# A change to a kernel

A Trainium2 kernel in Tile for eight cores. Each change is traced through the code before it is run; then its result is given, and at the end why.

## The inputs

From the reference program:

~~~python
kernel_name = 'mk_adj_resnorm_d2_adj_r2_1bdeec'
~~~

The reference program's inputs, by name, type and shape, before any split over the cores:

~~~text
x: bfloat16 [32, 256, 128]
adj: bfloat16 [32, 256, 256]
L0_gnn_w_se: bfloat16 [3, 128]
L0_gnn_b_se: bfloat16 [3]
L0_gnn_conv1_w: bfloat16 [128, 128, 1]
L0_gnn_bn1_g: bfloat16 [128]
L0_gnn_bn1_b: bfloat16 [128]
L0_gnn_bn1_m: bfloat16 [128]
L0_gnn_bn1_v: bfloat16 [128]
L0_gnn_conv2_w: bfloat16 [128, 128, 17]
L0_gnn_bn2_g: bfloat16 [128]
L0_gnn_bn2_b: bfloat16 [128]
L0_gnn_bn2_m: bfloat16 [128]
L0_gnn_bn2_v: bfloat16 [128]
L0_gnn_w_msg: bfloat16 [128, 128]
L0_gnn_b_msg: bfloat16 [128]
L0_gnn_w_ih: bfloat16 [384, 256]
L0_gnn_b_ih: bfloat16 [384]
L0_gnn_w_hh: bfloat16 [384, 128]
L0_gnn_b_hh: bfloat16 [384]
L1_gnn_eps: bfloat16 [1]
L1_gnn_W1: bfloat16 [128, 256]
L1_gnn_b1: bfloat16 [256]
L1_gnn_W2: bfloat16 [256, 128]
L1_gnn_b2: bfloat16 [128]
~~~

## The kernel

This version passes the check below.

~~~python
import numpy as np
import concourse.bass as bass
import concourse.tile as tile
from concourse import mybir
from concourse.libnrt import PhysicalAddress
from concourse.replica_groups import get_dma_mask_from_physical, logical_to_physical_core_id
BF = mybir.dt.bfloat16
F32 = mybir.dt.float32
AF = mybir.ActivationFunctionType
OP = mybir.AluOpType
EPS = 1e-5
NB = 4
P = 128
NT = 9
def input_shard_spec():
    eight = ("core_a", "core_b", "hbm")
    return {"x": (eight, None, None), "adj": (eight, None, None)}
def _dist_masks():
    rows = {
        0: (1, 0, 0, 0, 2, 0, 0, 0),
        1: (0, 1, 0, 0, 0, 0, 0, -1),
        2: (0, 1, -1, 0, 0, 0, 0, -1),
        3: (0, 0, 0, 1, 0, -1, 0, 0),
        4: (0, 0, 0, 1, 0, -1, 1, 0),
    }
    m = np.zeros((P, 8), np.float32)
    for p in range(P):
        m[p] = rows.get((p % 32) // 3, 0)
    return m
def kernel(tc: tile.TileContext, ins: dict, outs: list) -> None:
    nc = tc.nc
    pe, act, dve, pool, sp = nc.tensor, nc.scalar, nc.vector, nc.gpsimd, nc.sync
    out = outs[0][:]
    ins = {k: v[:] for k, v in ins.items()}
    E_ = mybir.EngineType
    with (
        tc.sbuf_pool(name="sb", bufs=1) as sb,
        tc.sbuf_pool(name="wk", bufs=4) as wk,
        tc.psum_pool(name="ps", bufs=8) as ps,
        tc.manual_schedule(engines={E_.PE, E_.Activation, E_.DVE, E_.Pool}),
    ):
        def bank(dt=F32):
            return ps.tile([P, 512 if dt == F32 else 1024], dt, name="bank", tag="bank")
        x_nat = sb.tile([P, NB, 2, P], BF, name="x_nat")
        adj_nat = sb.tile([P, NB, 2, 256], BF, name="adj_nat")
        c2_nat = sb.tile([P, P, 17], BF, name="c2_nat")
        c1_nat = sb.tile([P, P], BF, name="c1_nat")
        wmsg_nat = sb.tile([P, P], BF, name="wmsg_nat")
        wih_nat = sb.tile([P, 3, 256], BF, name="wih_nat")
        whh_nat = sb.tile([P, 3, P], BF, name="whh_nat")
        w1 = sb.tile([P, 256], BF, name="w1")
        w2 = sb.tile([P, 2, P], BF, name="w2")
        wse_nat = sb.tile([3, P], BF, name="wse_nat")
        vec_vg = sb.tile([4, P], BF, name="vec_vg")
        vec_mb = [sb.tile([2, P], BF, name=f"vec_mb{i}") for i in range(2)]
        vec_b = sb.tile([8, P], BF, name="vec_b")
        bmsg = sb.tile([1, P], BF, name="bmsg")
        b2 = sb.tile([1, P], BF, name="b2")
        eps_bc = sb.tile([P, 1], BF, name="eps_bc")
        masks = sb.tile([P, 8], F32, name="masks")
        masks_dram = nc.inline_tensor(_dist_masks(), name="dist_masks")
        every = sb.tile([P, NB, 8, 256], BF, name="every")
        outt = sb.tile([P, NB, 2, P], BF, name="outt")
        xv = ins["x"].rearrange("b (p j) d -> p b j d", j=2)
        av = ins["adj"].rearrange("b (p j) m -> p b j m", j=2)
        bn = lambda i, n: ins[f"L0_gnn_bn{i}_{n}"].unsqueeze(0)
        sp.dma_start(out=x_nat[:, 0:2], in_=xv[:, 0:2])
        sp.dma_start(out=x_nat[:, 2:4], in_=xv[:, 2:4])
        sp.dma_start(out=c1_nat[:], in_=ins["L0_gnn_conv1_w"].rearrange("o i k -> o (i k)"))
        sp.dma_start(out=vec_mb[0][0:1, :], in_=bn(1, "m"))
        sp.dma_start(out=vec_mb[0][1:2, :], in_=bn(1, "b"))
        sp.dma_start(out=wse_nat[:], in_=ins["L0_gnn_w_se"])
        sp.dma_start(out=c2_nat[:], in_=ins["L0_gnn_conv2_w"])
        sp.dma_start(out=masks[:], in_=masks_dram[:, :])
        sp.dma_start(out=adj_nat[:, 0:2], in_=av[:, 0:2])
        sp.dma_start(out=adj_nat[:, 2:4], in_=av[:, 2:4])
        sp.dma_start(out=wmsg_nat[:], in_=ins["L0_gnn_w_msg"])
        sp.dma_start(out=bmsg[:], in_=ins["L0_gnn_b_msg"].unsqueeze(0))
        sp.dma_start(out=wih_nat[:], in_=ins["L0_gnn_w_ih"].rearrange("(g p) c -> p g c", p=P))
        sp.dma_start(out=whh_nat[:], in_=ins["L0_gnn_w_hh"].rearrange("(g p) c -> p g c", p=P))
        sp.dma_start(out=w1[:], in_=ins["L1_gnn_W1"])
        sp.dma_start(out=w2[:], in_=ins["L1_gnn_W2"].rearrange("(k p) d -> p k d", p=P))
        sp.dma_start(out=b2[:], in_=ins["L1_gnn_b2"].unsqueeze(0))
        sp.dma_start(out=eps_bc[:], in_=ins["L1_gnn_eps"].unsqueeze(0).partition_broadcast(P))
        zeros = sb.tile([P, 512], BF, name="zeros")
        ident_f = sb.tile([P, P], F32, name="ident_f")
        ident = sb.tile([P, P], BF, name="ident")
        cent2 = sb.tile([P, P], BF, name="cent2")
        cent = sb.tile([P, P], BF, name="cent")
        centm = sb.tile([P, P], BF, name="centm")
        ones = sb.tile([1, P], BF, name="ones")
        mhalf = sb.tile([P, 8], F32, name="mhalf")
        root_eps = sb.tile([P, 1], F32, name="root_eps")
        hpad = sb.tile([P, 3, NB, 136], BF, name="hpad")
        wse_rep = sb.tile([P, 32], BF, name="wse_rep")
        pool.memset(ident_f[:], 0.0)
        pool.dma_start(out=vec_vg[0:1, :], in_=bn(1, "v"))
        pool.affine_select(
            out=ident_f[:], in_=ident_f[:], compare_op=OP.not_equal, fill=1.0, base=0,
            pattern=[[-1, P]], channel_multiplier=1,
        )
        pool.dma_start(out=vec_vg[1:2, :], in_=bn(2, "v"))
        pool.dma_start(out=vec_vg[2:3, :], in_=bn(1, "g"))
        pool.dma_start(out=vec_vg[3:4, :], in_=bn(2, "g"))
        pool.dma_start(out=vec_b[0:3, :], in_=ins["L0_gnn_b_ih"].rearrange("(g p) -> g p", p=P))
        pool.dma_start(out=vec_b[3:6, :], in_=ins["L0_gnn_b_hh"].rearrange("(g p) -> g p", p=P))
        pool.dma_start(out=vec_b[6:8, :], in_=ins["L1_gnn_b1"].rearrange("(g p) -> g p", p=P))
        pool.dma_start(out=vec_mb[1][0:1, :], in_=bn(2, "m"))
        pool.dma_start(out=vec_mb[1][1:2, :], in_=bn(2, "b"))
        dve.memset(zeros[:], 0.0)
        dve.memset(mhalf[:], -0.5)
        dve.memset(root_eps[:], (EPS / P) ** 0.5)
        dve.memset(ones[:], 1.0)
        dve.memset(hpad[:, :, :, 0:4], 0.0)
        dve.memset(hpad[:, :, :, 132:136], 0.0)
        dve.memset(wse_rep[:], 0.0)
        dve.tensor_copy(ident[:], ident_f[:])
        dve.tensor_scalar(cent2[:], ident_f[:], 2.0, -2.0 / P, op0=OP.mult, op1=OP.add)
        dve.tensor_scalar(centm[:], ident_f[:], -1.0, 1.0 / P, op0=OP.mult, op1=OP.add)
        dve.tensor_scalar(cent[:], ident_f[:], -1.0 / P, None, op0=OP.add)
        for b in range(NB):
            dve.memset(every[:, b, 1:8].rearrange("p r f -> p (r f)").bitcast(F32), 0.0)
        def warm(n):
            t = bank()
            for _ in range(n):
                pe.matmul(t[:], zeros[:, 0:P], zeros[:], start=True, stop=True)
        warm(5)
        xT = sb.tile([P, NB, 2, P], BF, name="xT")
        xTb = xT[:].rearrange("p b j n -> p b (j n)")
        for h in range(2):
            t = bank(BF)
            for k in range(4):
                b, j = 2 * h + k // 2, k % 2
                pe.transpose(t[:, k * P : (k + 1) * P], x_nat[:, b, j, :], ident[:])
            dst = xT[:, 2 * h : 2 * h + 2].rearrange("p b j n -> p (b j n)")
            if h == 0:
                act.copy(dst, t[:, 0:512])
            else:
                dve.tensor_copy(dst, t[:, 0:512])
        c1T = sb.tile([P, P], BF, name="c1T")
        t = bank(BF)
        pe.transpose(t[:, 0:P], c1_nat[:], ident[:])
        pe.transpose(t[:, P : P + 3], wse_nat[:], ident[0:3, 0:3])
        dve.tensor_copy(c1T[:], t[:, 0:P])
        dve.tensor_copy(
            wse_rep[:, 0:15].rearrange("p (r c) -> p r c", c=3),
            t[:, P : P + 3].unsqueeze(1).to_broadcast([P, 5, 3]),
        )
        vg = sb.tile([P, 4], F32, name="vg")
        bns = sb.tile([P, 2], F32, name="bns")
        s_ps = bank()
        for b in range(NB):
            pe.matmul(s_ps[32 * b : 32 * b + 32, 0:256], wse_rep[:], xTb[:, b], start=True, stop=True)
        c1_ps = []
        for h in range(2):
            t = bank()
            pe.matmul(t[:], c1T[:], xT[:, 2 * h : 2 * h + 2].rearrange("p b j n -> p (b j n)"), start=True, stop=True)
            c1_ps.append(t)
        t = bank(BF)
        pe.transpose(t[:, 0:4], vec_vg[:], ident[0:4, 0:4])
        dve.tensor_scalar(bns[:], t[:, 0:2], EPS, None, op0=OP.add)
        dve.tensor_copy(vg[:], t[:, 0:4])
        pool.tensor_tensor(bns[:], bns[:], mhalf[:, 0:2], op=OP.pow)
        warm(2)
        dve.tensor_tensor(bns[:], bns[:], vg[:, 2:4], op=OP.mult)
        diag2 = sb.tile([P, P], BF, name="diag2")
        dve.tensor_scalar(diag2[:], ident[:], bns[:, 1:2], None, op0=OP.mult)
        bnt = [sb.tile([P, 1], F32, name=f"bnt{i}") for i in range(2)]
        def shift(i):
            mb = sb.tile([P, 2], F32, name=f"mb{i}")
            t = bank(BF)
            pe.transpose(t[:, 0:2], vec_mb[i][:], ident[0:2, 0:2])
            dve.tensor_copy(mb[:], t[:, 0:2])
            dve.tensor_tensor(bnt[i][:], mb[:, 0:1], bns[:, i : i + 1], op=OP.mult)
            dve.tensor_tensor(bnt[i][:], mb[:, 1:2], bnt[i][:], op=OP.subtract)
        shift(0)
        sh = sb.tile([P, 256], BF, name="sh")
        q = sb.tile([P, 256], F32, name="q")
        qhi = sb.tile([P, 256], BF, name="qhi")
        tl = sb.tile([P, 256], F32, name="tl")
        tr = sb.tile([P, 256], F32, name="tr")
        L = sb.tile([P, 256], BF, name="L")
        R = sb.tile([P, 256], BF, name="R")
        mk = lambda i: masks[:, i : i + 1]
        dve.tensor_copy(sh[:], s_ps[:, 0:256])
        dve.tensor_tensor(q[:], sh[:], sh[:], op=OP.mult)
        pool.tensor_scalar(tl[:], sh[:], mk(0), mk(3), op0=OP.mult, op1=OP.add)
        pool.tensor_scalar(tr[:], sh[:], mk(4), mk(7), op0=OP.mult, op1=OP.add)
        dve.tensor_tensor(qhi[:], sh[:], sh[:], op=OP.mult)
        for h in range(2):
            tv = c1_ps[h][:].rearrange("p (b j n) -> p j b n", b=2, j=2)
            act.activation(
                hpad[:, 0:2, 2 * h : 2 * h + 2, 4:132], tv, AF.Relu, bias=bnt[0][:], scale=bns[:, 0:1]
            )
        dve.scalar_tensor_tensor(tl[:], q[:], mk(1), tl[:], op0=OP.mult, op1=OP.add)
        dve.scalar_tensor_tensor(tr[:], q[:], mk(5), tr[:], op0=OP.mult, op1=OP.add)
        dve.scalar_tensor_tensor(L[:], qhi[:], mk(2), tl[:], op0=OP.mult, op1=OP.add)
        dve.scalar_tensor_tensor(R[:], qhi[:], mk(6), tr[:], op0=OP.mult, op1=OP.add)
        for h in range(2):
            bs = slice(2 * h, 2 * h + 2)
            dve.tensor_tensor(hpad[:, 2, bs, 4:132], hpad[:, 0, bs, 4:132], hpad[:, 1, bs, 4:132], op=OP.add)
        E = sb.tile([P, NT, P], BF, name="E")
        D0 = sb.tile([P, NT, P], BF, name="D0")
        D1 = sb.tile([P, NT, P], BF, name="D1")
        O = sb.tile([P, 8, P], BF, name="O")
        for taps, dst in (((0, 2, 4, 6), E[:, 0:4]), ((8, 10, 12, 14), E[:, 4:8]),
                          ((16,), E[:, 8:9]), ((1, 3, 5, 7), O[:, 0:4]), ((9, 11, 13, 15), O[:, 4:8])):
            t = bank()
            for n, k in enumerate(taps):
                pe.matmul(
                    t[:, n * P : (n + 1) * P], c2_nat[:, :, k], diag2[:], start=n == 0, stop=n == len(taps) - 1
                )
            act.copy(dst.rearrange("p k o -> p (k o)"), t[:, 0 : len(taps) * P])
        adjT = sb.tile([P, NB, 2, 256], BF, name="adjT")
        AM = sb.tile([P, NB, 2, 256], BF, name="AM")
        adj_ps = []
        for h in range(2):
            t = bank(BF)
            for bb in range(2):
                b = 2 * h + bb
                for i in range(2):
                    for j in range(2):
                        pe.transpose(
                            t[:, bb * 512 + i * 256 + j * P :][:, 0:P],
                            adj_nat[:, b, j, :].rearrange("p (q i) -> p i q", i=2)[:, i, :], ident[:],
                        )
            adj_ps.append(t)
        def evac_adj(h):
            dve.tensor_copy(adjT[:, 2 * h : 2 * h + 2].rearrange("p b i n -> p (b i n)"), adj_ps[h][:])
        A = sb.tile([P, NB, 2, 256], BF, name="A")
        for b in range(NB):
            t = bank()
            rows = slice(32 * b, 32 * b + 32)
            for i in range(2):
                pe.matmul(
                    t[:, 256 * i : 256 * i + 256], L[rows, i * P : (i + 1) * P], R[rows, :], start=True, stop=True,
                    tile_position=(32 * b, 0),
                )
            act.activation(A[:, b].rearrange("p i n -> p (i n)"), t[:], AF.Exp)
        evac_adj(0)
        dve.tensor_tensor(D0[:, 0:8], O[:], E[:, 0:8], op=OP.subtract)
        dve.tensor_scalar(D0[:, 8:9], E[:, 8:9], -1.0, None, op0=OP.mult)
        pool.tensor_tensor(D1[:, 1:9], O[:], E[:, 1:9], op=OP.subtract)
        pool.tensor_scalar(D1[:, 0:1], E[:, 0:1], -1.0, None, op0=OP.mult)
        sg = sb.tile([1, 1], F32, name="sg")
        act.activation(sg[:], mhalf[0:1, 0:1], AF.Sigmoid)
        wmsgT = sb.tile([P, P], BF, name="wmsgT")
        t = bank(BF)
        pe.transpose(t[:, 0:P], wmsg_nat[:], ident[:])
        dve.tensor_copy(wmsgT[:], t[:, 0:P])
        for b in range(2):
            dve.tensor_tensor(AM[:, b], A[:, b], adjT[:, b], op=OP.mult)
        wihT = sb.tile([P, 2, 3, P], BF, name="wihT")
        whhT = sb.tile([P, 3, P], BF, name="whhT")
        msg = sb.tile([P, NB, 2, P], BF, name="msg")
        xnmp = sb.tile([P, NB, 256], BF, name="xnmp")
        xc = sb.tile([P, NB, 256], BF, name="xc")
        def conv_m(h):
            m = bank()
            for k in range(NT):
                pe.matmul(
                    m[:, 0:256], E[:, k, :], hpad[:, 2, 2 * h : 2 * h + 2, k : k + P], start=k == 0, stop=k == NT - 1
                )
            return m
        def conv_u(h, m):
            tm = wk.tile([P, 2, P], BF, name="tm")
            act.copy(tm[:].rearrange("p b n -> p (b n)"), m[:, 0:256])
            u = wk.tile([P, 2, 2, P], BF, name="u")
            for b in range(2):
                pool.tensor_tensor(
                    u[:, b], tm[:, b].unsqueeze(1).to_broadcast([P, 2, P]), xT[:, 2 * h + b], op=OP.add
                )
            return u
        def conv_q(h, q0, j):
            D, src = ((D0, 1), (D1, 0))[j]
            for k in range(NT):
                pe.matmul(
                    q0[:, j * 256 : j * 256 + 256], D[:, k, :], hpad[:, src, 2 * h : 2 * h + 2, k : k + P],
                    start=j == 0 and k == 0, stop=False,
                )
        def conv_end(h, q0, u):
            for j in range(2):
                pe.matmul(q0[:, j * 256 : j * 256 + 256], ident[:], u[:, :, j, :], start=False, stop=j == 1)
            act.activation(
                xc[:, 2 * h : 2 * h + 2].rearrange("p b (j n) -> p j b n", j=2),
                q0[:].rearrange("p (j b n) -> p j b n", j=2, b=2), AF.Relu, bias=bnt[1][:],
            )
        def messages(h):
            t = bank()
            pe.matmul(t[:], ones[:], bmsg[:].unsqueeze(1).to_broadcast([1, 4, P]), start=True, stop=False)
            for k in range(4):
                b, i = 2 * h + k // 2, k % 2
                pe.matmul(t[:, k * P : (k + 1) * P], xT[:, b, i, :], wmsgT[:], start=False, stop=k == 3)
            act.activation(msg[:, 2 * h : 2 * h + 2].rearrange("p b i e -> p (b i e)"), t[:], AF.Relu)
        def pass_messages(h):
            t = bank()
            for bb in range(2):
                b = 2 * h + bb
                for i in range(2):
                    pe.matmul(
                        t[:, bb * 256 : bb * 256 + 256], msg[:, b, i, :], AM[:, b, i, :], start=i == 0, stop=i == 1
                    )
            act.copy(xnmp[:, 2 * h : 2 * h + 2].rearrange("p b n -> p (b n)"), t[:])
        m = conv_m(0)
        messages(0)
        u0 = conv_u(0, m)
        messages(1)
        t = bank(BF)
        for c in range(2):
            for g in range(3):
                pe.transpose(t[:, (c * 3 + g) * P :][:, 0:P], wih_nat[:, g, c * P : (c + 1) * P], ident[:])
        dve.tensor_copy(wihT[:].rearrange("p c g o -> p (c g o)"), t[:, 0 : 6 * P])
        t = bank(BF)
        for g in range(3):
            pe.transpose(t[:, g * P : (g + 1) * P], whh_nat[:, g, :], ident[:])
        dve.tensor_copy(whhT[:].rearrange("p g o -> p (g o)"), t[:, 0 : 3 * P])
        shift(1)
        t = bank(BF)
        pe.transpose(t[:, 0:8], vec_b[:], ident[0:8, 0:8])
        vb = sb.tile([P, 8], F32, name="vb")
        dve.tensor_copy(vb[:], t[:, 0:8])
        brz = sb.tile([P, 2], F32, name="brz")
        dve.tensor_tensor(brz[:], vb[:, 0:2], vb[:, 3:5], op=OP.add)
        dve.tensor_scalar(brz[:, 1:2], brz[:, 1:2], -1.0, None, op0=OP.mult)
        evac_adj(1)
        for b in range(2, 4):
            dve.tensor_tensor(AM[:, b], A[:, b], adjT[:, b], op=OP.mult)
        diag = sb.tile([P, P], BF, name="diag")
        e1 = sb.tile([P, 1], F32, name="e1")
        dve.tensor_scalar(e1[:], eps_bc[:], 1.0, None, op0=OP.add)
        dve.tensor_scalar(diag[:], ident[:], e1[:], None, op0=OP.mult)
        w2c = sb.tile([P, 2, P], BF, name="w2c")
        b2c = sb.tile([1, P], BF, name="b2c")
        wm = sb.tile([P, 3], F32, name="wm")
        dve.reduce_sum(wm[:, 0:2], w2[:], axis=mybir.AxisListType.X)
        dve.reduce_sum(wm[0:1, 2:3], b2[:], axis=mybir.AxisListType.X)
        dve.tensor_scalar(wm[:, 0:2], wm[:, 0:2], 1.0 / P, None, op0=OP.mult)
        dve.tensor_scalar(wm[0:1, 2:3], wm[0:1, 2:3], 1.0 / P, None, op0=OP.mult)
        for k in range(2):
            dve.tensor_scalar(w2c[:, k, :], w2[:, k, :], wm[:, k : k + 1], None, op0=OP.subtract)
        dve.tensor_scalar(b2c[:], b2[:], wm[0:1, 2:3], None, op0=OP.subtract)
        def self_loops(h):
            for i in range(2):
                blk = adjT[:, 2 * h : 2 * h + 2, i, i * P : (i + 1) * P]
                pool.tensor_tensor(blk, blk, diag[:].unsqueeze(1).to_broadcast([P, 2, P]), op=OP.add)
        q0 = bank()
        conv_q(0, q0, 0)
        pass_messages(0)
        conv_q(0, q0, 1)
        conv_end(0, q0, u0)
        self_loops(0)
        gs = {}
        def gates_a(b):
            rg, zn = bank(), bank()
            gs[b] = rg, zn
            r_, g_, z_, n_ = rg[:, 0:256], rg[:, 256:512], zn[:, 0:256], zn[:, 256:512]
            x_, p_ = xTb[:, b], xnmp[:, b]
            pe.matmul(r_, whhT[:, 0, :], x_, start=True, stop=False)
            pe.matmul(g_, whhT[:, 2, :], x_, start=False, stop=False)
            pe.matmul(z_, whhT[:, 1, :], x_, start=True, stop=False)
            pe.matmul(r_, wihT[:, 1, 0, :], p_, start=False, stop=False)
            pe.matmul(z_, wihT[:, 1, 1, :], p_, start=False, stop=False)
            pe.matmul(n_, wihT[:, 1, 2, :], p_, start=False, stop=False)
        def gates_b(b):
            rg, zn = gs[b]
            r_, g_, z_, n_ = rg[:, 0:256], rg[:, 256:512], zn[:, 0:256], zn[:, 256:512]
            c_ = xc[:, b]
            pe.matmul(r_, wihT[:, 0, 0, :], c_, start=False, stop=True)
            pe.matmul(z_, wihT[:, 0, 1, :], c_, start=False, stop=False)
            pe.matmul(n_, wihT[:, 0, 2, :], c_, start=False, stop=True)
            r = wk.tile([P, 256], BF, name="r")
            zc = wk.tile([P, 256], BF, name="zc")
            act.activation(r[:], r_, AF.Sigmoid, bias=brz[:, 0:1])
            act.activation(zc[:], z_, AF.Sigmoid, bias=brz[:, 1:2], scale=-1.0)
            un = wk.tile([P, 256], BF, name="un")
            dve.scalar_tensor_tensor(un[:], g_, vb[:, 5:6], r[:], op0=OP.add, op1=OP.mult)
            xz = wk.tile([P, 256], BF, name="xz")
            dve.tensor_tensor(xz[:], xTb[:, b], zc[:], op=OP.mult)
            gs[b] = n_, un, zc, xz
        def s1(b):
            n_, un, zc, xz = gs[b]
            pe.matmul(n_, ident[:], un[:], start=False, stop=True, skip_group_check=True)
            nn = wk.tile([P, 256], BF, name="nn")
            act.activation(nn[:], n_, AF.Tanh, bias=vb[:, 2:3])
            nz = wk.tile([P, 256], BF, name="nz")
            dve.tensor_tensor(nz[:], nn[:], zc[:], op=OP.mult)
            c = bank()
            for j in range(2):
                cs = slice(j * P, (j + 1) * P)
                pe.matmul(c[:, cs], xT[:, b, j, :], cent2[:], start=j == 0, stop=False)
                pe.matmul(c[:, cs], xz[:, cs], centm[:], start=False, stop=False)
            gs[b] = c, nz
        def rstd(c):
            rs = wk.tile([P, 2], F32, name="rs")
            sq = wk.tile([P, P], BF, name="sq")
            for j in range(2):
                cj = c[:, j * P : (j + 1) * P]
                act.activation(
                    sq[:], cj, AF.Square, bias=root_eps[:], scale=P**-0.5, accum_out=rs[:, j : j + 1]
                )
            pool.tensor_tensor(rs[:], rs[:], mhalf[:, 0:2], op=OP.pow)
            return rs
        def s2(b):
            c, nz = gs[b]
            for j in range(2):
                cs = slice(j * P, (j + 1) * P)
                pe.matmul(c[:, cs], nz[:, cs], cent[:], start=False, stop=j == 1)
            rs = rstd(c)
            x1 = wk.tile([P, 2, P], BF, name="x1")
            dve.tensor_tensor(
                x1[:], c[:, 0:256].rearrange("p (j d) -> p j d", j=2), rs[:].unsqueeze(2).to_broadcast([P, 2, P]),
                op=OP.mult,
            )
            gs[b] = x1
        def s3(b):
            x1 = gs[b]
            ag = bank()
            for i in range(2):
                pe.matmul(ag[:, 0:256], x1[:, i, :], adjT[:, b, i, :], start=i == 0, stop=i == 1)
            hT = wk.tile([P, 256], BF, name="hT")
            act.copy(hT[:], ag[:, 0:256])
            o = bank()
            pe.matmul(
                o[:, 0:256], ones[:], b2c[:].unsqueeze(1).to_broadcast([1, 2, P]), start=True, stop=False
            )
            pe.matmul(o[:, 0:256], ident[:], x1[:].rearrange("p j d -> p (j d)"), start=False, stop=False)
            gs[b] = hT, o
        def s4(b):
            hT, o = gs[b]
            h1 = wk.tile([P, 2, 256], BF, name="h1")
            for k in range(2):
                t1 = bank()
                pe.matmul(t1[:, 0:256], w1[:, k * P : (k + 1) * P], hT[:], start=True, stop=True)
                if k == 0:
                    act.activation(h1[:, k, :], t1[:, 0:256], AF.Relu, bias=vb[:, 6:7])
                else:
                    dve.tensor_scalar(h1[:, k, :], t1[:, 0:256], vb[:, 7:8], 0.0, op0=OP.add, op1=OP.max)
            gs[b] = h1, o
        def s5(b):
            h1, o = gs[b]
            for k in range(2):
                for j in range(2):
                    pe.matmul(
                        o[:, j * P : (j + 1) * P], h1[:, k, j * P : (j + 1) * P], w2c[:, k, :],
                        start=False, stop=k == 1 and j == 1,
                    )
            rs = rstd(o)
            dve.tensor_tensor(
                outt[:, b], o[:, 0:256].rearrange("p (j d) -> p j d", j=2),
                rs[:].unsqueeze(2).to_broadcast([P, 2, P]), op=OP.mult,
            )
        ov = out.rearrange("(r b) (p j) d -> b p r (j d)", b=NB, j=2)
        def gather(cc, b):
            for arm in tc.SwitchCoreId([E_.Pool], n=128):
                r = arm.logical % 8
                first = arm.logical - r
                phys = [logical_to_physical_core_id(first + k) for k in range(8)]
                masks_in = [get_dma_mask_from_physical(p, phys[0]) for p in phys[1:]]
                root = PhysicalAddress.from_phys(phys[0])
                if r:
                    cc.remote_dma(
                        every[:, b, r, :], outt[:, b].rearrange("p j d -> p (j d)"), remote_sem=cc.sems[b],
                        pid=root.pnc, routing_id=root.rid, dma_engine_mask=masks_in[r - 1],
                    )
                else:
                    cc.wait_entry_barrier(synchronizes=[every[:, b]])
                    cc.wait_inc(cc.sems[b], sum(m.bit_count() for m in masks_in), acquire=[every[:, b]])
            sp.dma_start(out=ov[b][:, 0, :], in_=outt[:, b].rearrange("p j d -> p (j d)"))
            sp.dma_start(out=ov[b][:, 1:8, :], in_=every[:, b, 1:8, :])
        with tc.collective(replica_groups=[list(range(8))], shared_outs=[every[:]], sems=NB) as cc:
            gates_a(0)
            gates_b(0)
            gates_a(1)
            gates_b(1)
            m = conv_m(1)
            u1 = conv_u(1, m)
            s1(0)
            q1 = bank()
            conv_q(1, q1, 0)
            s1(1)
            s2(0)
            conv_q(1, q1, 1)
            s2(1)
            pass_messages(1)
            self_loops(1)
            conv_end(1, q1, u1)
            s3(0)
            gates_a(2)
            s4(0)
            s3(1)
            gates_b(2)
            gates_a(3)
            s5(0)
            s4(1)
            gates_b(3)
            s5(1)
            s1(2)
            s1(3)
            s2(2)
            gather(cc, 0)
            s2(3)
            gather(cc, 1)
            s3(2)
            s4(2)
            s3(3)
            s5(2)
            s4(3)
            s5(3)
            gather(cc, 2)
            gather(cc, 3)
~~~

## The check

Each version is built for the chip and then run in the instruction-level simulator with its race detector on. The run must end, and the outputs must be finite and agree with the reference within bounds. A version can fail by a data race, a semaphore race, a deadlock, NaN or inf, wrong values, a read of memory that it has not written, or a refusal by the build. The simulator fills memory that was never written with NaN and refuses most reads of bytes that still belong to an earlier tile. Tile gives a tile its slot at its first write; tiles of one tag take their slots in the order in which the code first writes them, while other ready work may be reordered; a deadlock over slots is found when the kernel is built.

## Change 1, to the kernel above

~~~diff
--- before.py
+++ after.py
@@ -55,7 +55,7 @@
         vec_mb = [sb.tile([2, P], BF, name=f"vec_mb{i}") for i in range(2)]
         vec_b = sb.tile([8, P], BF, name="vec_b")
         bmsg = sb.tile([1, P], BF, name="bmsg")
-        b2 = sb.tile([1, P], BF, name="b2")
+        b2 = sb.tile([P, P], BF, name="b2")
         eps_bc = sb.tile([P, 1], BF, name="eps_bc")
         masks = sb.tile([P, 8], F32, name="masks")
         masks_dram = nc.inline_tensor(_dist_masks(), name="dist_masks")
@@ -80,12 +80,11 @@
         sp.dma_start(out=whh_nat[:], in_=ins["L0_gnn_w_hh"].rearrange("(g p) c -> p g c", p=P))
         sp.dma_start(out=w1[:], in_=ins["L1_gnn_W1"])
         sp.dma_start(out=w2[:], in_=ins["L1_gnn_W2"].rearrange("(k p) d -> p k d", p=P))
-        sp.dma_start(out=b2[:], in_=ins["L1_gnn_b2"].unsqueeze(0))
+        sp.dma_start(out=b2[:], in_=ins["L1_gnn_b2"].unsqueeze(0).partition_broadcast(P))
         sp.dma_start(out=eps_bc[:], in_=ins["L1_gnn_eps"].unsqueeze(0).partition_broadcast(P))
         zeros = sb.tile([P, 512], BF, name="zeros")
         ident_f = sb.tile([P, P], F32, name="ident_f")
         ident = sb.tile([P, P], BF, name="ident")
-        cent2 = sb.tile([P, P], BF, name="cent2")
         cent = sb.tile([P, P], BF, name="cent")
         centm = sb.tile([P, P], BF, name="centm")
         ones = sb.tile([1, P], BF, name="ones")
@@ -115,11 +114,10 @@
         dve.memset(hpad[:, :, :, 132:136], 0.0)
         dve.memset(wse_rep[:], 0.0)
         dve.tensor_copy(ident[:], ident_f[:])
-        dve.tensor_scalar(cent2[:], ident_f[:], 2.0, -2.0 / P, op0=OP.mult, op1=OP.add)
         dve.tensor_scalar(centm[:], ident_f[:], -1.0, 1.0 / P, op0=OP.mult, op1=OP.add)
         dve.tensor_scalar(cent[:], ident_f[:], -1.0 / P, None, op0=OP.add)
-        for b in range(NB):
-            dve.memset(every[:, b, 1:8].rearrange("p r f -> p (r f)").bitcast(F32), 0.0)
+        def clear(b):
+            pool.memset(every[:, b, 1:8].rearrange("p r f -> p (r f)").bitcast(F32), 0.0)
         def warm(n):
             t = bank()
             for _ in range(n):
@@ -148,19 +146,22 @@
         )
         vg = sb.tile([P, 4], F32, name="vg")
         bns = sb.tile([P, 2], F32, name="bns")
+        warm(1)
         s_ps = bank()
         for b in range(NB):
             pe.matmul(s_ps[32 * b : 32 * b + 32, 0:256], wse_rep[:], xTb[:, b], start=True, stop=True)
+        t = bank(BF)
+        pe.transpose(t[:, 0:4], vec_vg[:], ident[0:4, 0:4])
+        dve.tensor_scalar(bns[:], t[:, 0:2], EPS, None, op0=OP.add)
+        dve.tensor_copy(vg[:], t[:, 0:4])
+        pool.tensor_tensor(bns[:], bns[:], mhalf[:, 0:2], op=OP.pow)
+        clear(0)
+        clear(1)
         c1_ps = []
         for h in range(2):
             t = bank()
             pe.matmul(t[:], c1T[:], xT[:, 2 * h : 2 * h + 2].rearrange("p b j n -> p (b j n)"), start=True, stop=True)
             c1_ps.append(t)
-        t = bank(BF)
-        pe.transpose(t[:, 0:4], vec_vg[:], ident[0:4, 0:4])
-        dve.tensor_scalar(bns[:], t[:, 0:2], EPS, None, op0=OP.add)
-        dve.tensor_copy(vg[:], t[:, 0:4])
-        pool.tensor_tensor(bns[:], bns[:], mhalf[:, 0:2], op=OP.pow)
         warm(2)
         dve.tensor_tensor(bns[:], bns[:], vg[:, 2:4], op=OP.mult)
         diag2 = sb.tile([P, P], BF, name="diag2")
@@ -330,15 +331,15 @@
         dve.tensor_scalar(e1[:], eps_bc[:], 1.0, None, op0=OP.add)
         dve.tensor_scalar(diag[:], ident[:], e1[:], None, op0=OP.mult)
         w2c = sb.tile([P, 2, P], BF, name="w2c")
-        b2c = sb.tile([1, P], BF, name="b2c")
+        b2c = sb.tile([P, P], BF, name="b2c")
         wm = sb.tile([P, 3], F32, name="wm")
         dve.reduce_sum(wm[:, 0:2], w2[:], axis=mybir.AxisListType.X)
-        dve.reduce_sum(wm[0:1, 2:3], b2[:], axis=mybir.AxisListType.X)
+        dve.reduce_sum(wm[:, 2:3], b2[:], axis=mybir.AxisListType.X)
         dve.tensor_scalar(wm[:, 0:2], wm[:, 0:2], 1.0 / P, None, op0=OP.mult)
-        dve.tensor_scalar(wm[0:1, 2:3], wm[0:1, 2:3], 1.0 / P, None, op0=OP.mult)
+        dve.tensor_scalar(wm[:, 2:3], wm[:, 2:3], 1.0 / P, None, op0=OP.mult)
         for k in range(2):
             dve.tensor_scalar(w2c[:, k, :], w2[:, k, :], wm[:, k : k + 1], None, op0=OP.subtract)
-        dve.tensor_scalar(b2c[:], b2[:], wm[0:1, 2:3], None, op0=OP.subtract)
+        dve.tensor_scalar(b2c[:], b2[:], wm[:, 2:3], None, op0=OP.subtract)
         def self_loops(h):
             for i in range(2):
                 blk = adjT[:, 2 * h : 2 * h + 2, i, i * P : (i + 1) * P]
@@ -375,7 +376,7 @@
             un = wk.tile([P, 256], BF, name="un")
             dve.scalar_tensor_tensor(un[:], g_, vb[:, 5:6], r[:], op0=OP.add, op1=OP.mult)
             xz = wk.tile([P, 256], BF, name="xz")
-            dve.tensor_tensor(xz[:], xTb[:, b], zc[:], op=OP.mult)
+            dve.scalar_tensor_tensor(xz[:], zc[:], -2.0, xTb[:, b], op0=OP.add, op1=OP.mult)
             gs[b] = n_, un, zc, xz
         def s1(b):
             n_, un, zc, xz = gs[b]
@@ -387,8 +388,7 @@
             c = bank()
             for j in range(2):
                 cs = slice(j * P, (j + 1) * P)
-                pe.matmul(c[:, cs], xT[:, b, j, :], cent2[:], start=j == 0, stop=False)
-                pe.matmul(c[:, cs], xz[:, cs], centm[:], start=False, stop=False)
+                pe.matmul(c[:, cs], xz[:, cs], centm[:], start=j == 0, stop=False)
             gs[b] = c, nz
         def rstd(c):
             rs = wk.tile([P, 2], F32, name="rs")
@@ -420,13 +420,11 @@
             hT = wk.tile([P, 256], BF, name="hT")
             act.copy(hT[:], ag[:, 0:256])
             o = bank()
-            pe.matmul(
-                o[:, 0:256], ones[:], b2c[:].unsqueeze(1).to_broadcast([1, 2, P]), start=True, stop=False
-            )
-            pe.matmul(o[:, 0:256], ident[:], x1[:].rearrange("p j d -> p (j d)"), start=False, stop=False)
-            gs[b] = hT, o
+            x1b = wk.tile([P, 2, P], BF, name="x1b")
+            pool.tensor_tensor(x1b[:], x1[:], b2c[:].unsqueeze(1).to_broadcast([P, 2, P]), op=OP.add)
+            gs[b] = hT, o, x1b
         def s4(b):
-            hT, o = gs[b]
+            hT, o, x1b = gs[b]
             h1 = wk.tile([P, 2, 256], BF, name="h1")
             for k in range(2):
                 t1 = bank()
@@ -435,6 +433,7 @@
                     act.activation(h1[:, k, :], t1[:, 0:256], AF.Relu, bias=vb[:, 6:7])
                 else:
                     dve.tensor_scalar(h1[:, k, :], t1[:, 0:256], vb[:, 7:8], 0.0, op0=OP.add, op1=OP.max)
+            pe.matmul(o[:, 0:256], ident[:], x1b[:].rearrange("p j d -> p (j d)"), start=True, stop=False)
             gs[b] = h1, o
         def s5(b):
             h1, o = gs[b]
@@ -472,29 +471,31 @@
             gates_b(0)
             gates_a(1)
             gates_b(1)
+            s1(0)
             m = conv_m(1)
             u1 = conv_u(1, m)
-            s1(0)
+            s1(1)
+            s2(0)
             q1 = bank()
             conv_q(1, q1, 0)
-            s1(1)
-            s2(0)
+            s2(1)
             conv_q(1, q1, 1)
-            s2(1)
+            conv_end(1, q1, u1)
+            s3(0)
             pass_messages(1)
             self_loops(1)
-            conv_end(1, q1, u1)
-            s3(0)
+            s3(1)
+            s4(0)
             gates_a(2)
-            s4(0)
-            s3(1)
             gates_b(2)
+            s4(1)
+            s5(0)
             gates_a(3)
-            s5(0)
-            s4(1)
             gates_b(3)
             s5(1)
             s1(2)
+            clear(2)
+            clear(3)
             s1(3)
             s2(2)
             gather(cc, 0)
@@ -503,8 +504,8 @@
             s3(2)
             s4(2)
             s3(3)
+            s4(3)
             s5(2)
-            s4(3)
             s5(3)
             gather(cc, 2)
             gather(cc, 3)
~~~

### Trace

1. The hunks in order:
   - `b2` grows to `[P, P]` and its load gains `partition_broadcast(P)`.
   - `cent2` goes.
   - The four DVE memsets of `every` become `clear(b)` on Pool.
   - `warm(1)` is added before `s_ps`. The `vec_vg` transpose with its `bns`/`vg` work moves ahead of `c1_ps`, followed by `clear(0)` and `clear(1)`.
   - `b2c` and `wm[:, 2:3]` now use all partitions.
   - `xz` becomes one `scalar_tensor_tensor`. `s1` drops the `cent2` matmul, and `start` moves to the `centm` one.
   - `s3` makes `x1b` on Pool (a new `wk` tag) and no longer writes `o`. `s4` writes `o` first, after the two `t1` banks.
   - The stage order inside the collective changes. `clear(2)` and `clear(3)` stand between `s1(2)` and `s1(3)`, and `s4(3)` precedes `s5(2)`.

2. Is the normalisation input still the same value? The old sum was `x·cent2 + (x·zc)·centm + nz·cent`, with `cent2 = 2·cent` and `centm = -cent`. The new `xz` is `(zc - 2)·x`, so `xz·centm = cent·(2x - zc·x)`. The algebra agrees. Rounding `xz` to bf16 costs one relative rounding of a value between x and 2x in size. No name `cent2` remains in use. Closed.

3. Are the accumulation flags right in `c`? For j=0, `start=True` clears the bits of the whole bank and writes columns 0:128. For j=1, `start=False` meets clear bits and overwrites columns 128:256. The `nz` matmuls in `s2` then add. This is the Trainium skill's PSUM rule that a matmul without `first_mm` overwrites where the bit is clear. The bank belongs to `c` alone. Closed.

4. Is `o` complete? `pe.matmul(o[:, 0:256], ident[:], x1b...)` has `start=True`, and the four matmuls of `s5` follow with `start=False`, the last with `stop`. The bias now enters through `x1b = x1 + b2c`. `b2c` is written on all 128 partitions by the DVE subtraction, from `b2` broadcast by DMA, with `wm[:, 2:3]` a sum over P elements scaled by 1/P. `ones` is still written and read in `messages`. Pool reads `x1` and `b2c`, both in SBUF, so it does not touch PSUM. Closed.

5. Do the eight bank slots still suffice? Live banks in code order inside the collective:
   - `gates_a(0)`: rg0, zn0. After `gates_b(0)`: zn0. `gates_a(1)` makes 3. After `gates_b(1)`: zn0, zn1.
   - `s1(0)` writes c0 while zn1 lives: 2. `conv_m(1)` adds m: 3. After `s1(1)`: c0, c1. `s2(0)` leaves c1. `q1` makes 2. After `conv_end`: 0.
   - `s3(0)`, `pass_messages(1)` and `s3(1)` each use one bank and drain it. `s4(0)` uses two t1 and o0, leaving o0. `gates_a(2)`: 3. After `gates_b(2)`: o0, zn2.
   - `s4(1)` reaches at most 5 (o0, zn2, two t1, o1). `s5(0)` leaves o1, zn2. `gates_a(3)`: 4. `gates_b(3)` leaves 3. `s5(1)` leaves zn2, zn3.
   - The tail (`s1(2)` to `s5(3)`) holds c2, c3, then o2, o3 with two t1: at most 4.

   The count never reaches 8, and every release depends on an earlier line. No slot deadlock follows.

6. Do the reordered stages read what has been written? `s3(0)` and `s3(1)` read `adjT` of b=0,1, completed by `self_loops(0)` before the collective. `gates_a(2)` reads `xnmp` after `pass_messages(1)`; `gates_b(2)` reads `xc` after `conv_end(1)`. `self_loops(1)` changes `adjT` of b=2,3 after `AM` was formed from it, and `s3(2)` comes later. `x1b` has four users and four slots. Closed.

7. Does moving the prelude break anything? `bns` takes its power on Pool from the DVE result, and `mhalf` was memset earlier. `clear(0)` follows on Pool. The `every` slice is 7·256 bf16 = 3584 bytes per partition, 896 fp32 words, aligned. Removing `cent2` and adding about 2.5 KiB changes little in SBUF. Closed.

8. Who else writes `every`? On the root core (r = 0), the seven peers write `every[:, b, r, :]` through `cc.remote_dma`. The clears write `every[:, b, 1:8]` on every core, the root included, so both touch the same bytes on the root. What orders the root's clear before a peer's write?

9. For b = 0 and 1 the clears are traced before `with tc.collective(... shared_outs=[every[:]] ...)`. The entry publishes the whole buffer to the peers, so its readiness can depend on those two memsets. For b = 2 and 3 the memset comes after the entry, between `s1(2)` and `s1(3)`. Previously all four came before it.

10. Does `cc.wait_entry_barrier(synchronizes=[every[:, b]])` close it? Only the root runs that line, and it makes the root wait for its peers; it tells no peer that the root's `clear(2)` is done. `cc.wait_inc(cc.sems[b], ...)` likewise makes the root wait for arrivals. Take a peer ahead of the root: it holds the root's entry signal, finishes its own `s5(2)` and sends `every[:, 2, r, :]`. The root may still be before `clear(2)` on its Pool queue.

11. Could the order come through `gather(cc, 0)`? The root's Pool issues `clear(2)` before its waits of gather 0, but the peers receive nothing from the root in gather 0. Their gather 2 depends on their own Pool queue and on entry readiness only. The engines of separate cores share no order, and the Trainium skill states that unsynchronised access to one memory is a hazard. The printed lines contain no edge from the root's `clear(2)` to a peer's remote write, unless the entry signal is sent later than the `with` line. The printed lines do not show when it is sent.

12. Weighing: arithmetic, flags, slots and the reordering hold. The unclosed place is `clear(2)` and `clear(3)` inside a collective that has already offered `every` to its peers. On equal timing the values may well come out right, but a race detector would see memset and remote write of the same bytes unordered. The forecast is a data race on `every[:, 2]` or `every[:, 3]` of the root, with the uncertainty lying in when the entry signal is sent.

Verdict before the run: it fails with a data race (chance of passing: 34 in 100).

### Result

The version failed with a data race.

~~~text
concourse.bass_interp.WorkerRaceCondition: Worker process crashed during simulation: 1 (exit code 1)
Worker 1 raised bass_rust.RaceCondition: Multi-core race on every_123: prior op issued by core 0, current op issued by core 3 (detected on core 0)
WRITE(every_123) without proper synchronization with prior op WRITE(every_123) which is core 0 Pool instruction #38, but this WRITE is only synchronized with core 0 Pool instructions through #21.
Prior Instruction I-661 :  PL Memset wait:S[DMAHOSTGEN0_88]>=16 out=[dt.float32@every_123_set+2176:[[4096, 128], [1, 896]]] mode=Const constant=0  update:S[Pool_88]++1 layer=timed_kernel
Current Instruction I-1044 :  PL RemoteDMAHostgenTriggerAnt wait:S[monotonic_255]>=R[Pool_monotonic_255_cnt] out=[dt.bfloat16@every_123_set+4864:[[8192, 128], [1, 256]]] in=[dt.bfloat16@outt_124_set+512:[[1024, 128], [1, 256]]] local_sem_update=SyncUpdate(sync_type='semaphore', id=129, ant_name='DMAHOSTGEN3_88', update_mode='sem-add-imm', update_value=16, update_reg=None) dma_engine_masks=[65535] alu_ops=[0] n_srcs=[1] n_dsts=[1] dst_core_ids=[4] dst_routing_ids=[0] dst_write_sems=[103] dst_write_sem_names=['collective_2_88'] src_core_ids=[256] src_read_sems=[256] src_read_sem_names=['']  laye [cut]
Prior Instruction Traceback:
File "kernel.py", line 497, in kernel
clear(2)
File "kernel.py", line 120, in clear
pool.memset(every[:, b, 1:8].rearrange("p r f -> p (r f)").bitcast(F32), 0.0)
Current Instruction Traceback:
File "kernel.py", line 510, in kernel
gather(cc, 2)
File "kernel.py", line 460, in gather
cc.remote_dma(
~~~

## Trying a fix

Steps 9 to 11 found it: I-661 is `clear(2)`, core 0's Pool instruction #38, and core 3's remote DMA I-1044 writes the same `every` bytes while ordered only behind core 0's Pool through #21. `clear(3)` repeats the slip; both must precede the collective's entry.

~~~diff
--- before.py
+++ after.py
@@ -244,4 +244,6 @@
         pool.tensor_tensor(D1[:, 1:9], O[:], E[:, 1:9], op=OP.subtract)
         pool.tensor_scalar(D1[:, 0:1], E[:, 0:1], -1.0, None, op0=OP.mult)
+        clear(2)
+        clear(3)
         sg = sb.tile([1, 1], F32, name="sg")
         act.activation(sg[:], mhalf[0:1, 0:1], AF.Sigmoid)
@@ -495,6 +497,4 @@
             s5(1)
             s1(2)
-            clear(2)
-            clear(3)
             s1(3)
             s2(2)
~~~

All four clears now stand before the `with` line that offers `every`, so the entry signal can cover them as it covered the original DVE memsets. They remain on Pool, after `D1`, and need no new tile, bank or semaphore wait from a later stage. The remaining risk is a second fault hidden by the race, in the reordered stages or in `x1b`; the counts of the trace speak against one. Chance of passing: 91 in 100.

The patched version passed the check.

The run confirms that with all four clears ahead of the entry the detector finds no race on `every`, for b=3 as well; the patched version was not run on a chip. That the signal covers the clears is inferred from the message and from this passing run. The patch cures the fault by supplying the missing order. It gives up only the late place of `clear(2)` and `clear(3)` between `s1(2)` and `s1(3)`. Any other point on Pool before the `with` line would likely serve too.

## Why change 1 failed

The rule, from the message: a local write that is to precede a peer's write of the same bytes must come before the point through which the peer is synchronized. What a peer's send is ordered after is the root's entry to the collective, and this kernel sends the peers no later signal that they wait for, so a clear of `every` has to stand before it. In the first passing kernel that order protected all four memsets, though they ran on DVE.

On a chip no overwrite is shown: core 3 reaches this send only after its own `s5(2)`, several stages past the place of `clear(2)`; but the engines of separate cores share no order, so this does not exclude one.

The trace in hindsight. The forecast was right, by the right cause. Steps 8 and 9 decided it, with steps 10 and 11 apart from what is corrected below.

Three steps are false in part. Step 10 says `cc.wait_inc` "makes the root wait for arrivals", and step 11 speaks of Pool's "waits of gather 0"; by default the call executes nothing and holds no engine, and this core's later accesses of the acquired buffer wait. Step 11 also says that a peer's gather 2 depends on its Pool queue and entry readiness only; the send reads `outt[:, 2]`, which DVE writes in that peer's `s5(2)`. Step 7 says "adding about 2.5 KiB"; `x1b` adds 4·512 = 2048 bytes, `cent2` frees 256, and `b2` and `b2c` already reserved their bytes on all partitions.

Steps 11 and 12 left open when the entry signal is sent; the message settles that what the peer received does not cover `clear(2)`. The race on `every[:, 3]` was not reported; the patched version moves that clear too, so no run tested it alone.

To carry over. When an initialising write to a buffer in `shared_outs` is moved, check that it still stands before the collective's entry, or before a later signal from this core that the peer waits for ahead of its write. Where the peer waits for nothing that follows from this core's later work, its remote write is ordered, as to this core's accesses, only after what the entry covers.
